# A change to a kernel

A Trainium2 kernel in Tile. Each change is traced through the code before it is run; then its result is given, and at the end why.

## The inputs

The reference program's inputs, by name, type and shape:

~~~text
L0_attn_hidden_states: float32 [16, 256, 128]
L0_attn_Wq: float32 [128, 128]
L0_attn_bq: float32 [128]
L0_attn_Wk: float32 [128, 128]
L0_attn_bk: float32 [128]
L0_attn_Wv: float32 [128, 128]
L0_attn_bv: float32 [128]
L0_attn_Wfq: float32 [128, 128]
L0_attn_bfq: float32 [128]
L0_attn_Wfk: float32 [128, 128]
L0_attn_bfk: float32 [128]
L0_ffn_norm_scale: float32 [128]
L0_ffn_gate_w: float32 [32, 128]
L0_ffn_gate_b: float32 [32]
L0_ffn_w1: float32 [32, 256, 128]
L0_ffn_b1: float32 [32, 256]
L0_ffn_w2: float32 [32, 128, 128]
L0_ffn_b2: float32 [32, 128]
~~~

## The kernel

This version passes the check below. Parts that the changes do not touch are left out, as marked.

~~~python
import math
from collections import deque
from contextlib import ExitStack
import concourse.bass as bass
import concourse.tile as tile
from concourse import mybir
from concourse.masks import make_identity
from concourse._compat import with_exitstack
F32 = mybir.dt.float32
BF16 = mybir.dt.bfloat16
U32 = mybir.dt.uint32
I32 = mybir.dt.int32
AF = mybir.ActivationFunctionType
ALU = mybir.AluOpType
AX = mybir.AxisListType
PE = mybir.EngineType.PE
POOL = mybir.EngineType.Pool
PSUM = bass.MemoryType.PSUM
DRAM = bass.MemoryType.DRAM
P = 128
NJ = 4
TB = NJ * P
SEQ = 2
GB = 4
GJ = GB * NJ
NE = 32
TOPK = 4
NH = 16
HD = 8
KVW = P + NH
EW = 3 * P
RB = 5
assert P * TOPK + NE * (RB - 1) == P * RB
BW = RB * P
BT = 25
RT = BT * RB
NT = (GJ * P + NE * (BT - 1)) // BT
NT = -(-NT // NJ) * NJ
NQ = NT // NJ
NB = NT * BT
LIMIT = 7.0
ALPHA = 1.702
EPS = 1e-5
SILU_LIMIT = ALPHA * LIMIT / (1.0 + math.exp(-ALPHA * LIMIT))
NONE = -1.0e38
ROUND = 8388608.0
# ... lines 47 to 69 left out
):
# ... lines 71 to 73 left out
    n_grp = n_blk // GB
    x_blk = x.rearrange("(b i p s) h -> b p i (s h)", i=SEQ, p=P, s=2)
    out_blk = out.rearrange("(b i p s) h -> b p i (s h)", i=SEQ, p=P, s=2)
    const = ctx.enter_context(tc.tile_pool(name="const", bufs=1))
    wpool = ctx.enter_context(tc.tile_pool(name="weights", bufs=1))
    grp = ctx.enter_context(tc.tile_pool(name="grp", bufs=2))
    tmp = ctx.enter_context(tc.tile_pool(name="tmp", bufs=2))
    small = ctx.enter_context(tc.tile_pool(name="small", bufs=2))
    ep = ctx.enter_context(tc.tile_pool(name="ep", bufs=2))
    dram = ctx.enter_context(tc.tile_pool(name="dram", bufs=1, space=DRAM))
    ps_h = ctx.enter_context(tc.tile_pool(name="ps_h", bufs=2, space=PSUM))
    ps_t = ctx.enter_context(tc.tile_pool(name="ps_t", bufs=1, space=PSUM))
    ps_o = ctx.enter_context(tc.tile_pool(name="ps_o", bufs=1, space=PSUM))
    ps_bg = ctx.enter_context(tc.tile_pool(name="ps_bg", bufs=4, space=PSUM))
    x_tiles = {}
    def load_x(b):
        xt = tmp.tile([P, NJ, P], F32, tag="rows", name=f"x_{b}", bufs=8)
        nc.sync.dma_start(xt.rearrange("p (i s) h -> p i (s h)", i=SEQ), x_blk[b])
        x_tiles[b] = xt
    for b in range(GB):
        load_x(b)
    def column(ap, name):
        t = const.tile([P, 1], F32, tag=name, name=name)
        nc.sync.dma_start(t, ap.rearrange("(p o) -> p o", o=1))
        return t
    def spread(ap, name, place=None):
        t = place
        if t is None:
            t = const.tile([P, ap.shape[0]], F32, tag=name, name=name)
        nc.sync.dma_start(t, ap.partition_broadcast(P))
        return t
    def square(ap, name, place=None):
        t = place
        if t is None:
            t = wpool.tile([P, P], F32, tag=name, name=name)
        nc.sync.dma_start(t, ap)
        return t
    ns_c = column(norm_scale, "ns_c")
    gate_sb = wpool.tile([P, NE], F32, tag="gate_sb", name="gate_sb")
    nc.sync.dma_start(gate_sb, gate_w)
    gb_s = spread(gate_b, "gb_s")
    b1_sb = tmp.tile([P, NE, 2], F32, tag="b1_sb", name="b1_sb", bufs=1)
    nc.sync.dma_start(b1_sb, b1)
    ident = const.tile([P, P], F32, tag="ident", name="ident")
    make_identity(nc, ident)
    def select(t, pattern, base, step):
        nc.gpsimd.affine_select(
            out=t, in_=t, compare_op=ALU.is_ge, fill=0.0,
            base=base, pattern=pattern, channel_multiplier=step,
        )
    upto_self = const.tile([P, 2, P], BF16, tag="upto_self", name="upto_self")
    nc.gpsimd.memset(upto_self, 1.0)
    select(upto_self[:, 0, :], [[1, P]], 0, -1)
    nc.vector.tensor_copy(upto_self[:, 1, :], ident)
    zero = tmp.tile([P, NJ * P], F32, tag="x1", name="zero", bufs=3)
    nc.gpsimd.memset(zero, 0.0)
    xs = [dram.tile([NB + GJ * P, BW], F32, tag=f"xs_{g}", name=f"xs_{g}") for g in range(n_grp)]
    ys = [dram.tile([NB, BW], F32, tag=f"ys_{g}", name=f"ys_{g}") for g in range(n_grp)]
    FILLS = NT // NJ // 2
    def cleared(g, pieces):
        part = NB * BW // P // (NT // NJ)
        rows = xs[g][0:NB, :].rearrange("n w -> (n w)").rearrange(
            "(p i c w) -> p i c w", p=P, i=FILLS, w=part
        )
        for i in pieces:
            nc.sync.dma_start(
                rows[:, i], zero[:, 0:part].unsqueeze(1).to_broadcast([P, 2, part])
            )
    w_sb = wpool.tile([P, NE, EW], F32, tag="w_sb", name="w_sb")
    for c in range(NE // 8):
        s = slice(c * 8, (c + 1) * 8)
        nc.sync.dma_start(w_sb[:, s, 0 : 2 * P], w1[:, s].rearrange("h e t f -> h e (t f)"))
    cleared(0, range(FILLS))
    for c in range(NE // 8):
        s = slice(c * 8, (c + 1) * 8)
        nc.sync.dma_start(w_sb[:, s, 2 * P : EW], w2[:, s])
    w_flat = w_sb.rearrange("p e c -> p (e c)")
    b2_sb = wpool.tile([P, P], F32, tag="b2_sb", name="b2_sb")
    for t in range(NJ):
        nc.sync.dma_start(b2_sb[t * NE : (t + 1) * NE, :], b2)
    banks = deque([(ps_bg, "bg")])
    def bank(name):
        pool, tag = banks[0]
        banks.rotate(-1)
        return pool.tile([P, TB], F32, tag=tag, name=name)
    wq_sb, wk_sb, wv_sb = square(wq, "wq_sb"), square(wk, "wk_sb"), square(wv, "wv_sb")
    fold_a, fold_b = (
        tmp.tile([P, RB, P], F32, tag="gt", name=f"fold_{i}", bufs=4) for i in range(2)
    )
    wfq_sb = square(wfq, "wfq_sb", fold_a[:, 0, :])
    wfk_sb = square(wfk, "wfk_sb", fold_a[:, 1, :])
    bq_c, bk_c = column(bq, "bq_c"), column(bk, "bk_c")
    bv_s = spread(bv, "bv_s", fold_a[:, 2, :])
    bfq_s = spread(bfq, "bfq_s", fold_a[:, 3, :])
    bfk_s = spread(bfk, "bfk_s", fold_a[:, 4, :])
    def transposed(src, name, pool=None, tag="bg"):
        width = src.shape[2]
        pt = (pool or ps_bg).tile([P, TB], F32, tag=tag, name=name)
        for j in range(NJ):
            nc.tensor.transpose(pt[:width, j * P : (j + 1) * P], src[:, j, :], ident)
        return pt
    less = fold_b[:, 0, :]
    nc.vector.tensor_scalar(less, ident, -1.0 / P, ns_c, ALU.add, ALU.mult)
    even = fold_b[:, 1, :]
    nc.gpsimd.memset(even, -1.0 / P)
    def folded(w, bias, chosen, name):
        width = bias.shape[1]
        pw = ps_h.tile([P, TB], F32, tag="ph", name=f"pw_{name}")[:, 0:width]
        nc.tensor.matmul(pw, less, w, start=True, stop=False)
        nc.tensor.matmul(pw, chosen, bias, start=False, stop=True)
        if len(w.shape) > 2:
            pw = pw.rearrange("p (e c) -> p e c", e=w.shape[1])
        nc.scalar.copy(w, pw)
    nc.vector.tensor_scalar(gb_s, gb_s, 1.0 / P, None, ALU.mult)
    folded(gate_sb, gb_s, ident, "gate")
    def fold_experts():
        for c in range(NE // 2):
            folded(
                w_sb[:, 2 * c : 2 * c + 2, 0 : 2 * P], b1_w.rearrange("p r f -> p (r f)"),
                pairs[c // (NE // 4)][:, c % (NE // 4), :], f"w{c}",
            )
        nc.vector.tensor_scalar(b2_sb, b2_sb, ALPHA, None, ALU.mult)
    def fold_attention():
        for w_a, b_a, w_b, b_b, name in (
            (wk_sb, bk_c, wfk_sb, bfk_s, "k"), (wq_sb, bq_c, wfq_sb, bfq_s, "q"),
        ):
            pw = ps_h.tile([P, TB], F32, tag="ph", name=f"pwa_{name}")
            nc.tensor.transpose(pw[:, 0:P], w_a, ident)
            c = small.tile([P, 1], F32, tag="wc", name=f"wc_{name}")
            nc.vector.tensor_reduce(c, pw[:, 0:P], AX.X, ALU.add)
            nc.vector.tensor_scalar(c, c, b_a, 1.0 / P, ALU.subtract, ALU.mult)
            wT = tmp.tile([P, P], F32, tag="wb", name=f"wT_{name}", bufs=1)
# ... lines 206 to 210 left out
        pw = ps_h.tile([P, TB], F32, tag="ph", name="pwa_v")
# ... lines 212 to 214 left out
        wv_b = tmp.tile([P, P], F32, tag="wb", name="wv_b", bufs=1)
        nc.vector.scalar_tensor_tensor(wv_b, bv_s, 1.0 / P, pw[:, 0:P], ALU.mult, ALU.add)
        nc.vector.tensor_tensor(wv_sb, wv_sb, wv_b, ALU.add)
    def moments(srcs, name):
        n = len(srcs) * NJ
        bufs = 2 if len(srcs) == 1 else 1
        stats = small.tile(
            [P, n, nc.vector.BN_STATS_DIM], F32, tag=f"stats{n}", name=f"st_{name}", bufs=bufs
        )
        mv = small.tile(
# ... lines 225 to 230 left out
    def inverse_root(v, y, t):
        nc.vector.tensor_scalar(
            t.bitcast(I32), v.bitcast(I32), 1, None, ALU.logical_shift_right
        )
        nc.vector.tensor_scalar(
            y.bitcast(I32), t.bitcast(I32), -1.0, float(0x5F3759DF), ALU.mult, ALU.add
        )
        for _ in range(3):
            nc.vector.scalar_tensor_tensor(t, y, -0.5, v, ALU.mult, ALU.mult)
            nc.vector.tensor_tensor(t, t, y, ALU.mult)
            nc.vector.scalar_tensor_tensor(y, t, 1.5, y, ALU.add, ALU.mult)
        return y
    def coefficients(srcs, name):
        mv = moments(srcs, name)
        mean, var = mv[:, :, 0], mv[:, :, 1]
        n = len(srcs) * NJ
        bufs = 2 if len(srcs) == 1 else 1
        def new(tag, k):
            return small.tile([P, k, n], F32, tag=f"{tag}{n}", name=f"{tag}_{name}", bufs=bufs)
        rr, it, co = new("rr", 2), new("it", 2), new("co", 4)
        ra = it[:, 0, :]
        nc.vector.tensor_scalar(rr[:, 0, :], var, EPS, None, ALU.add)
        nc.vector.reciprocal(ra, rr[:, 0, :])
        nc.vector.tensor_tensor(ra, ra, var, ALU.mult)
        nc.vector.tensor_scalar(rr[:, 1, :], ra, EPS, None, ALU.add)
        rr = inverse_root(rr, new("iy", 2), it)
        nc.vector.tensor_tensor(co[:, 0, :], rr[:, 0, :], rr[:, 1, :], ALU.mult)
        nc.vector.tensor_tensor(co[:, 1, :], co[:, 0, :], mean, ALU.mult)
        nc.vector.tensor_scalar(co[:, 1, :], co[:, 1, :], -1.0, 1.0, ALU.mult, ALU.add)
        nc.vector.tensor_scalar(co[:, 2, :], rr[:, 0, :], 0.5, 1.0, ALU.mult, ALU.add)
        nc.vector.scalar_tensor_tensor(
            co[:, 3, :], rr[:, 0, :], -0.5, mean, ALU.mult, ALU.mult
        )
        return co
    class Block:
        pass
    class Group:
        def __init__(self, g, name):
            self.g, self.name = g, name
            self.blocks = []
            self.n = grp.tile([P, GB], BF16, tag="n", name=f"n_{name}", bufs=3)
            self.row = grp.tile([P, 2, GJ], U32, tag="row", name=f"row_{name}", bufs=3)
        def held(self, b, tag, shape, dtype, bufs):
            t = grp.tile(shape, dtype, tag=tag, name=f"{tag}_{self.name}{b}", bufs=bufs)
            setattr(self.blocks[b], tag, t)
        def enter(self, b):
            self.blocks.append(Block())
            self.held(b, "tn", [P, NJ, P], F32, GB + 1)
            self.blocks[b].xr = dram.tile(
                [P, NJ * P], F32, tag=f"xr_{self.name}{b}", name=f"xr_{self.name}{b}"
            )
            self.held(b, "rank", [P, P], BF16, 2 * GB + 2)
            self.held(b, "combT", [P, P], F32, 2 * GB + 2)
            return self.blocks[b]
        def sort(self, b):
            self.held(b, "seg", [P, P], F32, 2 * GB + 2)
            self.held(b, "seg_b", [P, P], BF16, 2 * GB + 2)
            self.held(b, "off", [P, P], BF16, 2 * GB + 2)
            return self.blocks[b]
    def split(src, dtype, engine, tag, name, bufs=1):
        dst = tmp.tile([P, NJ, P], dtype, tag=tag, name=f"{tag}_{name}", bufs=bufs)
        if engine is nc.scalar:
            for t in range(NJ):
                engine.mul(dst[:, t, :], src, own[:, t : t + 1])
        else:
            engine.tensor_tensor(
                dst, src.unsqueeze(1).to_broadcast([P, NJ, P]),
                own.unsqueeze(2).to_broadcast([P, NJ, P]), ALU.mult,
            )
        return dst
    def route(st, src, b, co):
        name = f"{st.name}{b}"
        k = st.enter(b)
        tn = k.tn
        for j in range(NJ):
            nc.vector.tensor_scalar(
                tn[:, j, :], src[:, j, :], co[:, 0, j : j + 1], co[:, 1, j : j + 1],
                ALU.mult, ALU.add,
            )
        yield
        pt = transposed(tn, f"pt_{name}")
        tT = tmp.tile([P, TB], F32, tag="cols", name=f"tT_{name}", bufs=6)
        nc.scalar.copy(tT, pt)
        xr = tmp.tile([P, NJ, P], F32, tag="xr", name=f"xr_{name}", bufs=3)
        for j in range(NJ):
            nc.scalar.activation(
                xr[:, j, :], src[:, j, :], AF.Identity, scale=co[:, 2, j : j + 1],
                bias=co[:, 3, j : j + 1],
            )
        nc.scalar.dma_start(k.xr, xr.rearrange("p j h -> p (j h)"))
        yield
        pgate = bank(f"pgate_{name}").rearrange("p (j e) -> p j e", j=NJ)
        for j in range(NJ):
            nc.tensor.matmul(
                pgate[:, j, 0:NE], tT[:, j * P : (j + 1) * P], gate_sb, start=True, stop=True
            )
        g = small.tile([P, NJ, NE + TOPK], F32, tag="gates", name=f"gates_{name}")
        nc.gpsimd.memset(g[:, :, NE:], NONE)
        nc.scalar.copy(g[:, :, 0:NE], pgate[:, :, 0:NE])
        yield
        v8 = small.tile([P, NJ, 8], F32, tag="v8", name=f"v8_{name}")
        left = small.tile([P, NJ, NE + TOPK], F32, tag="left", name=f"left_{name}")
# ... lines 333 to 337 left out
        m = small.tile([P, NJ, NE], BF16, tag="m", name=f"m_{name}")
        nc.vector.tensor_tensor(m, left[:, :, 0:NE], g[:, :, 0:NE], ALU.not_equal)
        comb = small.tile([P, NJ, NE], F32, tag="comb", name=f"comb_{name}")
# ... lines 341 to 350 left out
        n = small.tile([P, 1], F32, tag="n32", name=f"n32_{name}")
# ... lines 352 to 355 left out
        mT = small.tile([P, P], BF16, tag="mT", name=f"mT_{name}")
# ... lines 357 to 359 left out
        ws = small.tile([P, NJ], F32, tag="ws", name=f"ws_{name}")
        nc.vector.tensor_reduce(ws, comb, AX.X, ALU.add)
        nc.vector.reciprocal(ws, ws)
        nc.vector.tensor_scalar(ws, ws, 0.5 / ALPHA, None, ALU.mult)
        nc.vector.tensor_tensor(
            comb, comb, ws.unsqueeze(2).to_broadcast([P, NJ, NE]), ALU.mult
        )
        yield
        pc = bank(f"pc_{name}")
        nc.tensor.transpose(pc[:, 0:P], comb.rearrange("p j e -> p (j e)"), ident)
        nc.scalar.copy(k.combT, pc[:, 0:P])
        yield
    scattered = {}
    def dispatch(st):
        name, n = st.name, st.n
        nx = small.tile([P, GB + 1], BF16, tag="nx", name=f"nx_{name}")
        nc.vector.memset(nx[:, 0:1], 0.0)
        with nc.allow_low_precision("whole numbers up to 128"):
            for b in range(GB):
                nc.vector.tensor_tensor(
                    nx[:, b + 1 : b + 2], nx[:, b : b + 1], n[:, b : b + 1], ALU.add
                )
        pq = bank(f"pq_{name}")
        nc.tensor.matmul(pq[:, 0:GB], tri, n, start=True, stop=True)
        nc.tensor.matmul(pq[:, 8 : 8 + GB], same, nx[:, 0:GB], start=True, stop=False)
        nc.tensor.matmul(pq[:, 8 : 8 + GB], late, n, start=False, stop=True)
        nc.tensor.matmul(pq[:, 16:18], same, nx[:, GB - 1 : GB + 1], start=True, stop=True)
        lo = small.tile([P, GB], F32, tag="lo", name=f"lo_{name}")
        hi = small.tile([P, GB], F32, tag="hi", name=f"hi_{name}")
        at = small.tile([P, GB], F32, tag="at", name=f"at_{name}")
        nc.vector.tensor_copy(lo, pq[:, 0:GB])
        nc.vector.tensor_tensor(hi, lo, n, ALU.add)
        nc.vector.tensor_tensor(at, pq[:, 8 : 8 + GB], lo, ALU.subtract)
        nt = small.tile([P, 2], F32, tag="nt", name=f"nt_{name}")
        nc.vector.tensor_scalar(
            nt, pq[:, 16:18], 1.0 / BT, (BT - 1) / (2.0 * BT), ALU.mult, ALU.add
        )
        nt_b = small.tile([P, 2], BF16, tag="nt_b", name=f"nt_b_{name}")
        with nc.allow_low_precision("whole numbers up to 32"):
            nc.vector.tensor_scalar(nt_b, nt, ROUND, ROUND, ALU.add, ALU.subtract)
        pf = bank(f"pf_{name}")
        for c in range(2):
            nc.tensor.matmul(
                pf[:, 2 * c : 2 * c + 2], first_exp[:, c, :], nt_b, start=True, stop=True
            )
        f = small.tile([P, 4], F32, tag="f", name=f"f_{name}")
        nc.vector.tensor_copy(f, pf[:, 0:4])
        nc.vector.scalar_tensor_tensor(
            at, f[:, 1:2].to_broadcast([P, GB]), float(BT), at, ALU.mult, ALU.add
        )
        pick = small.tile([P, GB, 2 * NJ], F32, tag="pick", name=f"pick_{name}")
        nc.vector.tensor_copy(pick[:, :, NJ:], own.unsqueeze(1).to_broadcast([P, GB, NJ]))
        nc.vector.tensor_tensor(
            pick[:, :, 0:NJ], at.unsqueeze(2).to_broadcast([P, GB, NJ]),
            own.unsqueeze(1).to_broadcast([P, GB, NJ]), ALU.mult,
        )
        yield
        past = small.tile([NE, NT], BF16, tag="past", name=f"past_{name}")
        nc.vector.tensor_scalar(past, iota_f[:NE, 0:NT], f[:NE, 3:4], None, ALU.is_ge)
        pex = bank(f"pex_{name}")
        nc.tensor.matmul(pex[:, 0:NT], ones[:NE, :], past, start=True, stop=True)
        st.at_w = small.tile([P, NT], I32, tag="at_w", name=f"at_w_{name}")
        ex = small.tile([P, NT], F32, tag="ex", name=f"ex_{name}")
        nc.vector.tensor_scalar(ex, pex[:, 0:NT], float(NE - 1), None, ALU.min)
        nc.vector.tensor_scalar(st.at_w, ex, float(EW), None, ALU.mult)
        yield
        sc = []
        for b in range(GB):
            js = slice(b * NJ, (b + 1) * NJ)
            k = st.sort(b)
            seg = k.seg
            nc.vector.tensor_scalar(seg, iota_f, lo[:, b : b + 1], None, ALU.is_ge)
            nc.vector.scalar_tensor_tensor(
                seg, iota_f, hi[:, b : b + 1], seg, ALU.is_lt, ALU.mult
            )
            nc.vector.scalar_tensor_tensor(
                k.off, iota_f, lo[:, b : b + 1], seg, ALU.subtract, ALU.mult
            )
            nc.scalar.copy(k.seg_b, seg)
            pi = bank(f"pi_{name}{b}")
            nc.tensor.matmul(pi[:, 0 : 2 * NJ], seg, pick[:, b, :], start=True, stop=True)
            num = small.tile([P, 2, NJ], F32, tag="num", name=f"num_{name}{b}")
            nc.vector.tensor_scalar(num[:, 0, :], pi[:, 0:NJ], self_f, None, ALU.add)
# ... lines 443 to 455 left out
            for t in range(NJ):
                j = b * NJ + t
                o = tmp.tile([P, RB, P], F32, tag="o", name=f"o_{name}{j}")
                nc.vector.tensor_tensor(
                    o, pa[:, t, :].unsqueeze(1).to_broadcast([P, RB, P]),
                    place.unsqueeze(2).to_broadcast([P, RB, P]), ALU.is_equal,
                )
                s = tmp.tile([P, RB, P], F32, tag="s", name=f"s_{name}{j}", bufs=3)
                p0 = bank(f"p0_{name}{j}").rearrange("p (r h) -> p r h", h=P)
                p1 = bank(f"p1_{name}{j}")
                for r in range(RB):
                    nc.tensor.matmul(
                        p0[:, r, :] if r < 4 else p1[:, 0:P], o[:, r, :], k.tn[:, t, :],
                        start=True, stop=True,
                    )
                nc.scalar.copy(s[:, 0:4, :], p0)
                nc.scalar.copy(s[:, 4, :], p1[:, 0:P])
                ins = nc.gpsimd.indirect_dma_start(
                    out=xs[st.g][:, :],
                    out_offset=bass.IndirectOffsetOnAxis(ap=st.row[:, 1, j : j + 1], axis=0),
                    in_=s.rearrange("p r h -> p (r h)"),
                    in_offset=None,
                )
                for other in sc:
                    tc.declare_no_dep(
                        ins.ins, other.ins, reason="blocks of a group are all different"
                    )
                sc.append(ins)
                yield
        scattered[name] = sc
    def loaded(tab, q, engine, top):
        _, vals = nc.values_load_multi_w_load_instructions(
            tab[0:1, q * NJ : (q + 1) * NJ], engines=[engine],
            min_val=0, max_val=top, skip_runtime_bounds_check_because="made on the chip from at most NE - 1",
        )
        return vals
    def experts(st, beside):
        name, g = st.name, st.g
        xs_q = xs[g][0:NB, :].rearrange("(q j n) (r h) -> q j (n r) h", j=NJ, n=BT, r=RB)
        ys_q = ys[g].rearrange("(q j n) (r h) -> q j (n r) h", j=NJ, n=BT, r=RB)
        xT, w1_q, hw = {}, {}, {}
        parts = slice(0, RT // 16 * 16), slice(RT // 16 * 16, RT)
        def enter(q):
            xq = ep.tile([RT, NJ, P], F32, tag="xq", name=f"xq_{name}_{q}", bufs=2)
            for rows in parts:
                nc.sync.dma_start(xq[rows], xs_q[q].rearrange("j m h -> m j h")[rows])
            at = loaded(st.at_w, q, POOL, (NE - 1) * EW)
            w1_q[q] = []
            for c in range(2):
                w = ep.tile([P, 2, 2 * P], F32, tag="w1", name=f"w1_{name}_{q}_{c}", bufs=5)
                for s in range(2):
                    nc.gpsimd.tensor_copy(
                        w[:, s, :], w_flat[:, bass.ds(at[2 * c + s], 2 * P)]
                    )
                w1_q[q].append(w)
            pt = ps_t.tile([P, NJ, P], F32, tag="tp", name=f"pxT_{name}_{q}")
            for t in range(NJ):
                nc.tensor.transpose(pt[:, t, 0:RT], xq[:, t, :], ident[:RT, :RT])
            xT[q] = ep.tile([P, NJ, RT], F32, tag="xT", name=f"xT_{name}_{q}")
            nc.scalar.copy(xT[q], pt[:, :, 0:RT])
        def first(q):
            a = ep.tile([P, NJ, RT], F32, tag="a", name=f"a_{name}_{q}")
            lin = ep.tile([P, NJ, RT], F32, tag="lin", name=f"lin_{name}_{q}", bufs=1)
            x_q, w_q = xT.pop(q), w1_q.pop(q)
            for c in range(2):
                ph = ps_h.tile([P, 2, 2, P], F32, tag="ph", name=f"ph_{name}_{q}_{c}")
# ... lines 522 to 535 left out
        def second(q):
            at = loaded(st.at_w, q, PE, (NE - 1) * EW)
            hT = hw.pop(q)
            po = ps_o.tile([P, NJ, P], F32, tag="po", name=f"po_{name}_{q}")
# ... lines 540 to 544 left out
            yq = ep.tile([RT, NJ, P], F32, tag="yq", name=f"yq_{name}_{q}", bufs=2)
# ... lines 546 to 557 left out
    def combined(st, b, tag):
# ... lines 559 to 562 left out
        xr = tmp.tile([P, NJ, P], F32, tag="xr", name=f"xri_{name}", bufs=3)
        nc.sync.dma_start(xr.rearrange("p j h -> p (j h)"), k.xr)
        got = []
        for t in range(NJ):
            j = b * NJ + t
            gt = tmp.tile([P, RB, P], F32, tag="gt", name=f"gt_{st.name}{j}", bufs=4)
# ... lines 569 to 575 left out
        def flat(a):
            return a.rearrange("p t c -> p (t c)")
# ... lines 578 to 581 left out
        wb = tmp.tile([P, NJ * P], F32, tag="wb", name=f"wb_{name}", bufs=1)
# ... lines 583 to 585 left out
        for i in range(2):
            ts = slice(2 * i * P, 2 * (i + 1) * P)
            u = tmp.tile([P, RB, 2, P], F32, tag="u", name=f"u_{name}{i}", bufs=2)
# ... lines 589 to 601 left out
        r = tmp.tile([P, NJ, P], F32, tag=tag, name=f"{tag}_{name}", bufs=3)
        nc.vector.tensor_tensor(r, pu, xr, ALU.add)
        yield r
    def logits(hT, w, name):
        pl = bank(f"plog_{name}").rearrange("p (j e) -> p j e", j=NJ)
        for j in range(NJ):
            nc.tensor.matmul(pl[:, j, :], hT[:, j * P : (j + 1) * P], w, start=True, stop=True)
        nm = small.tile([P, NJ], F32, tag="nm", name=f"nm_{name}", bufs=4)
        nc.vector.tensor_reduce(nm, pl, AX.X, ALU.max, negate=True)
        return pl, nm
    def exponentials(pl, nm, name, sums):
        z = tmp.tile([P, NJ, P], F32, tag="rows", name=f"z_{name}", bufs=8)
        for j in range(NJ):
            nc.scalar.activation(
                z[:, j, :], pl[:, j, :], AF.Exp, bias=nm[:, j : j + 1],
                accum_out=None if sums is None else sums[:, j : j + 1],
            )
        return z
    def attention(x1, name):
        mv = moments([x1], f"a{name}")
        rs = small.tile([P, NJ], F32, tag="rs", name=f"rs_{name}")
        sh = small.tile([P, NJ], F32, tag="sh", name=f"sh_{name}")
# ... lines 624 to 628 left out
        h = tmp.tile([P, NJ, P], F32, tag="rows", name=f"h_{name}", bufs=8)
# ... lines 630 to 636 left out
        hT = tmp.tile([P, TB], F32, tag="cols", name=f"hT_{name}", bufs=6)
        nc.scalar.copy(hT, ph)
        yield
        zs = small.tile([P, NJ], F32, tag="zs", name=f"zs_{name}")
# ... lines 641 to 653 left out
        v = tmp.tile([P, NJ, KVW], F32, tag="v", name=f"v_{name}", bufs=2)
# ... lines 655 to 666 left out
        kv = tmp.tile([P, SEQ, KVW], F32, tag="kv", name=f"kv_{name}")
# ... lines 668 to 671 left out
        pq = transposed(q, f"pq_{name}")
        qT = tmp.tile([P, TB], F32, tag="cols", name=f"qT_{name}", bufs=6)
        nc.scalar.copy(qT, pq)
        yield
        x2 = tmp.tile([P, NJ, P], F32, tag="rows", name=f"x2_{name}", bufs=8)
        for i in range(SEQ):
# ... lines 678 to 684 left out
            rd = small.tile([P, 2, NH], F32, tag="rd", name=f"rd_{name}_{i}")
# ... lines 686 to 695 left out
        yield x2
    waiting = deque()
    def step(n=1):
        for _ in range(n):
            while waiting:
                try:
                    next(waiting[0])
                    break
                except StopIteration:
                    waiting.popleft()
    def finish():
        while waiting:
            step()
    first = [Group(g, f"f{g}") for g in range(n_grp)]
    last = {}
    def staggered(chains, gap, most=2):
        chains = deque(chains)
        going = deque()
        while chains or going:
            if chains and len(going) < most and (not going or going[-1][1] >= gap):
                going.append([chains.popleft(), 0])
            for c in list(going):
                try:
                    next(c[0])
                    c[1] += 1
                    yield
                except StopIteration:
                    going.remove(c)
    def routes(g, gap, most):
        srcs = []
        for b in range(GB):
            if g > 0:
                load_x(g * GB + b)
            srcs.append(x_tiles.pop(g * GB + b))
        co = coefficients(srcs, f"f{g}")
        yield
        def block(b):
            if g > 0:
                cleared(g, range(b * FILLS // GB, (b + 1) * FILLS // GB))
            yield from route(first[g], srcs[b], b, co[:, :, b * NJ : (b + 1) * NJ])
        yield from staggered((block(b) for b in range(GB)), gap, most)
    def enter(g):
        yield from routes(g, 2, 2)
        yield from dispatch(first[g])
    def middle(g):
        last[g] = Group(g, f"l{g}")
        def block(b):
            for x1 in combined(first[g], b, "x1"):
                yield
            for x2 in attention(x1, f"{g}{b}"):
                yield
            yield from route(last[g], x2, b, coefficients([x2], f"l{g}{b}"))
        yield from staggered((block(b) for b in range(GB)), 12)
        yield from dispatch(last[g])
    def leave(g):
        def block(b):
            for y in combined(last[g], b, "x1"):
                yield
            nc.sync.dma_start(
                out_blk[g * GB + b], y.rearrange("p (i s) h -> p i (s h)", i=SEQ)
            )
            yield
        yield from staggered((block(b) for b in range(GB)), 3)
    banks.extend([(ps_bg, "bg"), (ps_o, "po"), (ps_bg, "bg"), (ps_bg, "bg"), (ps_t, "tp")])
    nc.vector.tensor_scalar(b1_sb[:, :, 1], b1_sb[:, :, 1], 1.0, None, ALU.add)
    pb1 = bank("pb1")
    nc.tensor.transpose(pb1[: 2 * NE, 0:P], b1_sb.rearrange("p e t -> p (e t)"), ident)
    b1_t = tmp.tile([2 * NE, P], F32, tag="wb", name="b1_t", bufs=1)
    nc.vector.tensor_scalar(b1_t, pb1[: 2 * NE, 0:P], 1.0 / P, None, ALU.mult)
    part = const.tile([2 * NE, 4], F32, tag="part", name="part")
    nc.vector.tensor_reduce(
        part, ident[: 2 * NE, 0 : 2 * NE].rearrange("p (c r) -> p r c", r=4), AX.X, ALU.add
    )
    pair = const.tile([2 * NE, NE // 2], F32, tag="pair", name="pair")
    nc.vector.tensor_reduce(
        pair, ident[: 2 * NE, 0 : 2 * NE].rearrange("p (c r) -> p c r", r=4), AX.X, ALU.add
    )
    b1_w = tmp.tile([2 * NE, 4, P], F32, tag="comb4", name="b1_w", bufs=2)
    nc.gpsimd.tensor_tensor(
        b1_w, b1_t.unsqueeze(1).to_broadcast([2 * NE, 4, P]),
        part.unsqueeze(2).to_broadcast([2 * NE, 4, P]), ALU.mult,
    )
    pairs = []
    for i in range(2):
        pr = tmp.tile([2 * NE, NE // 4, P], F32, tag="u", name=f"pairs_{i}", bufs=2)
        nc.gpsimd.tensor_copy(
            pr,
            pair[:, i * NE // 4 : (i + 1) * NE // 4].unsqueeze(2).to_broadcast(
                [2 * NE, NE // 4, P]
            ),
        )
        pairs.append(pr)
    waiting.append(routes(0, 1, GB))
    finish()
    iota_f = const.tile([P, P], F32, tag="iota_f", name="iota_f")
    iota_u = fold_b[:, 2, :].bitcast(U32)
    nc.gpsimd.iota(iota_u, pattern=[[1, P]], base=0, channel_multiplier=0)
    nc.vector.tensor_copy(iota_f, iota_u)
    place = const.tile([P, RB], F32, tag="place", name="place")
    nc.vector.tensor_scalar(place, iota_f[:, 0:RB], 1.0, None, ALU.add)
    self_f = const.tile([P, 1], F32, tag="self_f", name="self_f")
    spare = const.tile([P, GJ], F32, tag="spare", name="spare")
    self_u = const.tile([P, 1], U32, tag="self_u", name="self_u")
    nc.gpsimd.iota(self_u, pattern=[[0, 1]], base=0, channel_multiplier=1)
    nc.vector.tensor_copy(self_f, self_u)
    nc.vector.tensor_scalar(spare, iota_f[:, 0:GJ], float(P), float(NB), ALU.mult, ALU.add)
    ones = const.tile([P, P], BF16, tag="ones", name="ones")
    nc.gpsimd.memset(ones, 1.0)
    tri = const.tile([P, P], BF16, tag="tri", name="tri")
    same = const.tile([P, P], BF16, tag="same", name="same")
    late = const.tile([P, P], BF16, tag="late", name="late")
    first_exp = const.tile([P, 2, P], BF16, tag="first_exp", name="first_exp")
    nc.gpsimd.memset(tri, 1.0)
    nc.gpsimd.memset(same, 0.0)
    nc.gpsimd.memset(late, 0.0)
    nc.gpsimd.memset(first_exp, 1.0)
    tri_v = tri.rearrange("p (t e) -> p t e", t=NJ)
    select(tri_v, [[NE, NJ], [1, NE]], -1, -1)
    select(tri_v, [[-NE, NJ], [0, NE]], 0, 1)
    for t in range(NJ):
        for u in range(NJ):
            nc.gpsimd.affine_select(
                out=same[:, t * NE : (t + 1) * NE], in_=same[:, t * NE : (t + 1) * NE],
                compare_op=ALU.not_equal, fill=1.0,
                base=-u * NE, pattern=[[-1, NE]], channel_multiplier=1,
            )
            if u < t:
                nc.gpsimd.affine_select(
                    out=late[:, t * NE : (t + 1) * NE], in_=late[:, t * NE : (t + 1) * NE],
                    compare_op=ALU.not_equal, fill=1.0,
                    base=-u * NE, pattern=[[-1, NE]], channel_multiplier=1,
                )
    for c in range(2):
        v = first_exp[:, c, :].rearrange("p (t e) -> p t e", t=NJ)
        select(v, [[0, NJ], [1, NE]], c - 1, -1)
    own = const.tile([P, NJ], F32, tag="own", name="own")
    nc.gpsimd.memset(own, 1.0)
    select(own, [[-NE, NJ]], 0, 1)
    select(own, [[NE, NJ]], NE - 1, -1)
    minus = const.tile([P, NJ, P], BF16, tag="minus", name="minus")
    nc.vector.tensor_scalar(
        minus, own.unsqueeze(2).to_broadcast([P, NJ, P]), -float(RB), None, ALU.mult
    )
    mask = const.tile([P, KVW], F32, tag="mask", name="mask")
    nc.gpsimd.memset(mask, 1.0)
    for part, inner in ((mask[:, 0:P], HD), (mask[:, P:KVW], 1)):
        nc.gpsimd.affine_select(
            out=part, in_=part, compare_op=ALU.is_ge, fill=0.0,
            base=0, pattern=[[-HD, NH], [0, inner]], channel_multiplier=1,
        )
        nc.gpsimd.affine_select(
            out=part, in_=part, compare_op=ALU.is_ge, fill=0.0,
            base=HD - 1, pattern=[[HD, NH], [0, inner]], channel_multiplier=-1,
        )
    waiting.append(dispatch(first[0]))
    finish()
    fold_experts()
    banks.clear()
    banks.append((ps_bg, "bg"))
    fold_attention()
    beside = [enter(1), middle(0), middle(1), leave(0)]
    steps = [2, 5, 5, 2]
    for i in range(2 * n_grp):
        waiting.append(beside[i])
        experts(first[i] if i < n_grp else last[i - n_grp], lambda: step(steps[i]))
        finish()
    waiting.append(leave(1))
    finish()
_PRE = "L0_attn_"
_FFN = "L0_ffn_"
_OUT = (16, 256, 128)
def _laid_out(np, inputs):
    def get(name):
        return np.asarray(inputs[name])
# ... lines 870 to 891 left out
def kernel(**inputs):
# ... lines 893 to 899 left out
    for name, a in _laid_out(_np, inputs).items():
        a = _np.ascontiguousarray(a)
        arrays[f"in_{name}_dram"] = a
        args.append(
            nc.dram_tensor(
# ... lines 905 to 908 left out
    args.append(
        nc.dram_tensor("out_0_dram", (n * s, h), _mybir.dt.float32, kind="ExternalOutput").ap()
# ... lines 911 to 916 left out
~~~

## The check

Each version is built for the chip and then run in the instruction-level simulator with its race detector on. The run must end, and the outputs must be finite and agree with the reference within bounds. A version can fail by a data race, a semaphore race, a deadlock, NaN or inf, wrong values, a read of memory that it has not written, or a refusal by the build. The simulator fills memory that was never written with NaN and refuses most reads of bytes that still belong to an earlier tile. Tile gives a tile its slot at its first write; tiles of one tag take their slots in the order in which the code first writes them, while other ready work may be reordered; a deadlock over slots is found when the kernel is built. The race detector takes semaphore waits and drains, with what follows from them, as order. Queue order serves between TensorE's matmuls and transposes, except in the row-tile case below; on another engine it does not order a compute instruction's write after an earlier compute instruction's read, whatever the distance. It also counts as data races, when nothing orders them, two engines on one PSUM bank and 32-partition quadrant, reads included; two matmuls from different row tiles of one tiling mode into one bank and quadrant; and two Pool instructions in which different Q7 cores both read or both write the same 16 partitions, the cores being counted from each operand's start partition. A wait on an engine's compute instruction covers its earlier compute instructions. Most reads of SBUF or PSUM bytes last written under another tensor's name are refused, padding included.

## Change 1, to the kernel above

~~~diff
--- before.py
+++ after.py
@@ -90,8 +90,6 @@
         xt = tmp.tile([P, NJ, P], F32, tag="rows", name=f"x_{b}", bufs=8)
         nc.sync.dma_start(xt.rearrange("p (i s) h -> p i (s h)", i=SEQ), x_blk[b])
         x_tiles[b] = xt
-    for b in range(GB):
-        load_x(b)
     def column(ap, name):
         t = const.tile([P, 1], F32, tag=name, name=name)
         nc.sync.dma_start(t, ap.rearrange("(p o) -> p o", o=1))
@@ -112,8 +110,12 @@
     gate_sb = wpool.tile([P, NE], F32, tag="gate_sb", name="gate_sb")
     nc.sync.dma_start(gate_sb, gate_w)
     gb_s = spread(gate_b, "gb_s")
+    for b in range(GB):
+        load_x(b)
     b1_sb = tmp.tile([P, NE, 2], F32, tag="b1_sb", name="b1_sb", bufs=1)
     nc.sync.dma_start(b1_sb, b1)
+    fold_b = tmp.tile([P, RB, P], F32, tag="gt", name="fold_b", bufs=4)
+    zero = tmp.tile([P, RB, P], F32, tag="gt", name="zero", bufs=4)
     ident = const.tile([P, P], F32, tag="ident", name="ident")
     make_identity(nc, ident)
     def select(t, pattern, base, step):
@@ -121,61 +123,93 @@
             out=t, in_=t, compare_op=ALU.is_ge, fill=0.0,
             base=base, pattern=pattern, channel_multiplier=step,
         )
+    less = fold_b[:, 0, :]
+    nc.vector.tensor_scalar(less, ident, -1.0 / P, ns_c, ALU.add, ALU.mult)
+    even = fold_b[:, 1, :]
+    nc.gpsimd.memset(even, -1.0 / P)
     upto_self = const.tile([P, 2, P], BF16, tag="upto_self", name="upto_self")
     nc.gpsimd.memset(upto_self, 1.0)
     select(upto_self[:, 0, :], [[1, P]], 0, -1)
     nc.vector.tensor_copy(upto_self[:, 1, :], ident)
-    zero = tmp.tile([P, NJ * P], F32, tag="x1", name="zero", bufs=3)
+    iota_f = const.tile([P, P], F32, tag="iota_f", name="iota_f")
+    iota_u = fold_b[:, 2, :].bitcast(U32)
+    nc.gpsimd.iota(iota_u, pattern=[[1, P]], base=0, channel_multiplier=0)
+    nc.vector.tensor_copy(iota_f, iota_u)
+    place = const.tile([P, RB], F32, tag="place", name="place")
+    nc.vector.tensor_scalar(place, iota_f[:, 0:RB], 1.0, None, ALU.add)
+    self_f = const.tile([P, 1], F32, tag="self_f", name="self_f")
+    spare = const.tile([P, GJ], F32, tag="spare", name="spare")
+    self_u = fold_b[:, 4, 0:1].bitcast(U32)
+    nc.gpsimd.iota(self_u, pattern=[[0, 1]], base=0, channel_multiplier=1)
+    nc.vector.tensor_copy(self_f, self_u)
+    nc.vector.tensor_scalar(spare, iota_f[:, 0:GJ], float(P), float(NB), ALU.mult, ALU.add)
+    FREE = (NB - GJ * -(-P * TOPK // RB)) // P
+    assert (NB - GJ * -(-P * TOPK // RB)) % P == 0
+    step_f = const.tile([P, FREE], F32, tag="step_f", name="step_f")
+    nc.vector.tensor_scalar(step_f, iota_f[:, 0:FREE], float(P), None, ALU.mult)
+    place_f = const.tile([P, FREE], F32, tag="place_f", name="place_f")
+    nc.vector.tensor_scalar(place_f, step_f, self_f, None, ALU.add)
+    ones = const.tile([P, P], BF16, tag="ones", name="ones")
+    nc.gpsimd.memset(ones, 1.0)
+    tri = const.tile([P, P], BF16, tag="tri", name="tri")
+    same = const.tile([P, P], BF16, tag="same", name="same")
+    late = const.tile([P, P], BF16, tag="late", name="late")
+    first_exp = const.tile([P, 2, P], BF16, tag="first_exp", name="first_exp")
+    nc.gpsimd.memset(tri, 1.0)
+    expert = fold_b[:, 3, 0:NE]
+    nc.vector.tensor_reduce(
+        expert, ident.rearrange("p (t e) -> p e t", t=NJ), AX.X, ALU.add
+    )
+    for t in (same, late):
+        nc.vector.tensor_copy(
+            t.rearrange("p (t e) -> p t e", t=NJ),
+            expert.unsqueeze(1).to_broadcast([P, NJ, NE]),
+        )
+    nc.gpsimd.memset(first_exp, 1.0)
+    tri_v = tri.rearrange("p (t e) -> p t e", t=NJ)
+    select(tri_v, [[NE, NJ], [1, NE]], -1, -1)
+    select(tri_v, [[-NE, NJ], [0, NE]], 0, 1)
+    select(late.rearrange("p (t e) -> p t e", t=NJ), [[NE, NJ], [0, NE]], -1, -1)
+    for c in range(2):
+        v = first_exp[:, c, :].rearrange("p (t e) -> p t e", t=NJ)
+        select(v, [[0, NJ], [1, NE]], c - 1, -1)
+    own = const.tile([P, NJ], F32, tag="own", name="own")
+    nc.gpsimd.memset(own, 1.0)
+    select(own, [[-NE, NJ]], 0, 1)
+    select(own, [[NE, NJ]], NE - 1, -1)
     nc.gpsimd.memset(zero, 0.0)
     xs = [dram.tile([NB + GJ * P, BW], F32, tag=f"xs_{g}", name=f"xs_{g}") for g in range(n_grp)]
     ys = [dram.tile([NB, BW], F32, tag=f"ys_{g}", name=f"ys_{g}") for g in range(n_grp)]
-    FILLS = NT // NJ // 2
-    def cleared(g, pieces):
-        part = NB * BW // P // (NT // NJ)
-        rows = xs[g][0:NB, :].rearrange("n w -> (n w)").rearrange(
-            "(p i c w) -> p i c w", p=P, i=FILLS, w=part
-        )
-        for i in pieces:
-            nc.sync.dma_start(
-                rows[:, i], zero[:, 0:part].unsqueeze(1).to_broadcast([P, 2, part])
-            )
     w_sb = wpool.tile([P, NE, EW], F32, tag="w_sb", name="w_sb")
     for c in range(NE // 8):
         s = slice(c * 8, (c + 1) * 8)
         nc.sync.dma_start(w_sb[:, s, 0 : 2 * P], w1[:, s].rearrange("h e t f -> h e (t f)"))
-    cleared(0, range(FILLS))
-    for c in range(NE // 8):
-        s = slice(c * 8, (c + 1) * 8)
-        nc.sync.dma_start(w_sb[:, s, 2 * P : EW], w2[:, s])
-    w_flat = w_sb.rearrange("p e c -> p (e c)")
     b2_sb = wpool.tile([P, P], F32, tag="b2_sb", name="b2_sb")
     for t in range(NJ):
         nc.sync.dma_start(b2_sb[t * NE : (t + 1) * NE, :], b2)
-    banks = deque([(ps_bg, "bg")])
-    def bank(name):
-        pool, tag = banks[0]
-        banks.rotate(-1)
-        return pool.tile([P, TB], F32, tag=tag, name=name)
     wq_sb, wk_sb, wv_sb = square(wq, "wq_sb"), square(wk, "wk_sb"), square(wv, "wv_sb")
-    fold_a, fold_b = (
-        tmp.tile([P, RB, P], F32, tag="gt", name=f"fold_{i}", bufs=4) for i in range(2)
-    )
+    fold_a = tmp.tile([P, RB, P], F32, tag="gt", name="fold_a", bufs=4)
     wfq_sb = square(wfq, "wfq_sb", fold_a[:, 0, :])
     wfk_sb = square(wfk, "wfk_sb", fold_a[:, 1, :])
     bq_c, bk_c = column(bq, "bq_c"), column(bk, "bk_c")
     bv_s = spread(bv, "bv_s", fold_a[:, 2, :])
     bfq_s = spread(bfq, "bfq_s", fold_a[:, 3, :])
     bfk_s = spread(bfk, "bfk_s", fold_a[:, 4, :])
+    for c in range(NE // 8):
+        s = slice(c * 8, (c + 1) * 8)
+        nc.sync.dma_start(w_sb[:, s, 2 * P : EW], w2[:, s])
+    w_flat = w_sb.rearrange("p e c -> p (e c)")
+    banks = deque([(ps_bg, "bg")])
+    def bank(name):
+        pool, tag = banks[0]
+        banks.rotate(-1)
+        return pool.tile([P, TB], F32, tag=tag, name=name)
     def transposed(src, name, pool=None, tag="bg"):
         width = src.shape[2]
         pt = (pool or ps_bg).tile([P, TB], F32, tag=tag, name=name)
         for j in range(NJ):
             nc.tensor.transpose(pt[:width, j * P : (j + 1) * P], src[:, j, :], ident)
         return pt
-    less = fold_b[:, 0, :]
-    nc.vector.tensor_scalar(less, ident, -1.0 / P, ns_c, ALU.add, ALU.mult)
-    even = fold_b[:, 1, :]
-    nc.gpsimd.memset(even, -1.0 / P)
     def folded(w, bias, chosen, name):
         width = bias.shape[1]
         pw = ps_h.tile([P, TB], F32, tag="ph", name=f"pw_{name}")[:, 0:width]
@@ -311,13 +345,6 @@
         pt = transposed(tn, f"pt_{name}")
         tT = tmp.tile([P, TB], F32, tag="cols", name=f"tT_{name}", bufs=6)
         nc.scalar.copy(tT, pt)
-        xr = tmp.tile([P, NJ, P], F32, tag="xr", name=f"xr_{name}", bufs=3)
-        for j in range(NJ):
-            nc.scalar.activation(
-                xr[:, j, :], src[:, j, :], AF.Identity, scale=co[:, 2, j : j + 1],
-                bias=co[:, 3, j : j + 1],
-            )
-        nc.scalar.dma_start(k.xr, xr.rearrange("p j h -> p (j h)"))
         yield
         pgate = bank(f"pgate_{name}").rearrange("p (j e) -> p j e", j=NJ)
         for j in range(NJ):
@@ -369,8 +396,16 @@
         nc.tensor.transpose(pc[:, 0:P], comb.rearrange("p j e -> p (j e)"), ident)
         nc.scalar.copy(k.combT, pc[:, 0:P])
         yield
+        xr = tmp.tile([P, NJ, P], F32, tag="xr", name=f"xr_{name}", bufs=3)
+        for j in range(NJ):
+            nc.scalar.activation(
+                xr[:, j, :], src[:, j, :], AF.Identity, scale=co[:, 2, j : j + 1],
+                bias=co[:, 3, j : j + 1],
+            )
+        nc.scalar.dma_start(k.xr, xr.rearrange("p j h -> p (j h)"))
+        yield
     scattered = {}
-    def dispatch(st):
+    def dispatch(st, clear=False):
         name, n = st.name, st.n
         nx = small.tile([P, GB + 1], BF16, tag="nx", name=f"nx_{name}")
         nc.vector.memset(nx[:, 0:1], 0.0)
@@ -390,13 +425,18 @@
         nc.vector.tensor_copy(lo, pq[:, 0:GB])
         nc.vector.tensor_tensor(hi, lo, n, ALU.add)
         nc.vector.tensor_tensor(at, pq[:, 8 : 8 + GB], lo, ALU.subtract)
-        nt = small.tile([P, 2], F32, tag="nt", name=f"nt_{name}")
+        nt = small.tile([P, 1], F32, tag="nt", name=f"nt_{name}")
         nc.vector.tensor_scalar(
-            nt, pq[:, 16:18], 1.0 / BT, (BT - 1) / (2.0 * BT), ALU.mult, ALU.add
+            nt, pq[:, 17:18], 1.0 / BT, (BT - 1) / (2.0 * BT), ALU.mult, ALU.add
         )
         nt_b = small.tile([P, 2], BF16, tag="nt_b", name=f"nt_b_{name}")
-        with nc.allow_low_precision("whole numbers up to 32"):
-            nc.vector.tensor_scalar(nt_b, nt, ROUND, ROUND, ALU.add, ALU.subtract)
+        with nc.allow_low_precision("whole numbers up to 82"):
+            nc.vector.tensor_scalar(
+                nt_b[:, 0:1], nt, ROUND, ROUND, ALU.add, ALU.subtract
+            )
+            nc.vector.scalar_tensor_tensor(
+                nt_b[:, 1:2], nt_b[:, 0:1], float(BT), pq[:, 17:18], ALU.mult, ALU.subtract
+            )
         pf = bank(f"pf_{name}")
         for c in range(2):
             nc.tensor.matmul(
@@ -405,7 +445,7 @@
         f = small.tile([P, 4], F32, tag="f", name=f"f_{name}")
         nc.vector.tensor_copy(f, pf[:, 0:4])
         nc.vector.scalar_tensor_tensor(
-            at, f[:, 1:2].to_broadcast([P, GB]), float(BT), at, ALU.mult, ALU.add
+            at, f[:, 0:1].to_broadcast([P, GB]), float(BT), at, ALU.mult, ALU.add
         )
         pick = small.tile([P, GB, 2 * NJ], F32, tag="pick", name=f"pick_{name}")
         nc.vector.tensor_copy(pick[:, :, NJ:], own.unsqueeze(1).to_broadcast([P, GB, NJ]))
@@ -415,7 +455,7 @@
         )
         yield
         past = small.tile([NE, NT], BF16, tag="past", name=f"past_{name}")
-        nc.vector.tensor_scalar(past, iota_f[:NE, 0:NT], f[:NE, 3:4], None, ALU.is_ge)
+        nc.vector.tensor_scalar(past, iota_f[:NE, 0:NT], f[:NE, 2:3], None, ALU.is_ge)
         pex = bank(f"pex_{name}")
         nc.tensor.matmul(pex[:, 0:NT], ones[:NE, :], past, start=True, stop=True)
         st.at_w = small.tile([P, NT], I32, tag="at_w", name=f"at_w_{name}")
@@ -424,6 +464,40 @@
         nc.vector.tensor_scalar(st.at_w, ex, float(EW), None, ALU.mult)
         yield
         sc = []
+        def scatter(index, rows):
+            ins = nc.gpsimd.indirect_dma_start(
+                out=xs[st.g][:, :],
+                out_offset=bass.IndirectOffsetOnAxis(ap=index, axis=0),
+                in_=rows.rearrange("p r h -> p (r h)"),
+                in_offset=None,
+            )
+            for other in sc:
+                tc.declare_no_dep(
+                    ins.ins, other.ins, reason="blocks of a group are all different"
+                )
+            sc.append(ins)
+        if clear:
+            from_f = small.tile([NE, FREE], F32, tag="from_f", name=f"from_f_{name}", bufs=1)
+            nc.vector.tensor_scalar(
+                from_f, step_f[:NE], -1.0, f[:NE, 1:2], ALU.mult, ALU.add
+            )
+            begun = tmp.tile([NE, FREE, P], BF16, tag="o", name=f"begun_{name}")
+            nc.vector.tensor_tensor(
+                begun, iota_f[:NE].unsqueeze(1).to_broadcast([NE, FREE, P]),
+                from_f.unsqueeze(2).to_broadcast([NE, FREE, P]), ALU.is_ge,
+            )
+            pz = bank(f"pz_{name}")[:, 0 : 2 * FREE].rearrange("p (k c) -> p k c", c=2)
+            for k in range(FREE):
+                nc.tensor.matmul(pz[:, k, :], begun[:, k, :], nt_b[:NE], start=True, stop=True)
+            free = small.tile([P, FREE], F32, tag="free", name=f"free_{name}", bufs=1)
+            nc.vector.scalar_tensor_tensor(
+                free, pz[:, :, 0], float(BT), place_f, ALU.mult, ALU.add
+            )
+            free_u = small.tile([P, FREE], U32, tag="free_u", name=f"free_u_{name}", bufs=1)
+            nc.vector.tensor_tensor(free_u, free, pz[:, :, 1], ALU.subtract)
+            for k in range(FREE):
+                scatter(free_u[:, k : k + 1], zero)
+            yield
         for b in range(GB):
             js = slice(b * NJ, (b + 1) * NJ)
             k = st.sort(b)
@@ -470,17 +544,7 @@
                     )
                 nc.scalar.copy(s[:, 0:4, :], p0)
                 nc.scalar.copy(s[:, 4, :], p1[:, 0:P])
-                ins = nc.gpsimd.indirect_dma_start(
-                    out=xs[st.g][:, :],
-                    out_offset=bass.IndirectOffsetOnAxis(ap=st.row[:, 1, j : j + 1], axis=0),
-                    in_=s.rearrange("p r h -> p (r h)"),
-                    in_offset=None,
-                )
-                for other in sc:
-                    tc.declare_no_dep(
-                        ins.ins, other.ins, reason="blocks of a group are all different"
-                    )
-                sc.append(ins)
+                scatter(st.row[:, 1, j : j + 1], s)
                 yield
         scattered[name] = sc
     def loaded(tab, q, engine, top):
@@ -730,13 +794,11 @@
         co = coefficients(srcs, f"f{g}")
         yield
         def block(b):
-            if g > 0:
-                cleared(g, range(b * FILLS // GB, (b + 1) * FILLS // GB))
             yield from route(first[g], srcs[b], b, co[:, :, b * NJ : (b + 1) * NJ])
         yield from staggered((block(b) for b in range(GB)), gap, most)
     def enter(g):
         yield from routes(g, 2, 2)
-        yield from dispatch(first[g])
+        yield from dispatch(first[g], True)
     def middle(g):
         last[g] = Group(g, f"l{g}")
         def block(b):
@@ -771,14 +833,12 @@
         pair, ident[: 2 * NE, 0 : 2 * NE].rearrange("p (c r) -> p c r", r=4), AX.X, ALU.add
     )
     b1_w = tmp.tile([2 * NE, 4, P], F32, tag="comb4", name="b1_w", bufs=2)
-    nc.gpsimd.tensor_tensor(
-        b1_w, b1_t.unsqueeze(1).to_broadcast([2 * NE, 4, P]),
-        part.unsqueeze(2).to_broadcast([2 * NE, 4, P]), ALU.mult,
-    )
+    for r in range(4):
+        nc.scalar.mul(b1_w[:, r, :], b1_t, part[:, r : r + 1])
     pairs = []
     for i in range(2):
         pr = tmp.tile([2 * NE, NE // 4, P], F32, tag="u", name=f"pairs_{i}", bufs=2)
-        nc.gpsimd.tensor_copy(
+        nc.scalar.copy(
             pr,
             pair[:, i * NE // 4 : (i + 1) * NE // 4].unsqueeze(2).to_broadcast(
                 [2 * NE, NE // 4, P]
@@ -787,51 +847,6 @@
         pairs.append(pr)
     waiting.append(routes(0, 1, GB))
     finish()
-    iota_f = const.tile([P, P], F32, tag="iota_f", name="iota_f")
-    iota_u = fold_b[:, 2, :].bitcast(U32)
-    nc.gpsimd.iota(iota_u, pattern=[[1, P]], base=0, channel_multiplier=0)
-    nc.vector.tensor_copy(iota_f, iota_u)
-    place = const.tile([P, RB], F32, tag="place", name="place")
-    nc.vector.tensor_scalar(place, iota_f[:, 0:RB], 1.0, None, ALU.add)
-    self_f = const.tile([P, 1], F32, tag="self_f", name="self_f")
-    spare = const.tile([P, GJ], F32, tag="spare", name="spare")
-    self_u = const.tile([P, 1], U32, tag="self_u", name="self_u")
-    nc.gpsimd.iota(self_u, pattern=[[0, 1]], base=0, channel_multiplier=1)
-    nc.vector.tensor_copy(self_f, self_u)
-    nc.vector.tensor_scalar(spare, iota_f[:, 0:GJ], float(P), float(NB), ALU.mult, ALU.add)
-    ones = const.tile([P, P], BF16, tag="ones", name="ones")
-    nc.gpsimd.memset(ones, 1.0)
-    tri = const.tile([P, P], BF16, tag="tri", name="tri")
-    same = const.tile([P, P], BF16, tag="same", name="same")
-    late = const.tile([P, P], BF16, tag="late", name="late")
-    first_exp = const.tile([P, 2, P], BF16, tag="first_exp", name="first_exp")
-    nc.gpsimd.memset(tri, 1.0)
-    nc.gpsimd.memset(same, 0.0)
-    nc.gpsimd.memset(late, 0.0)
-    nc.gpsimd.memset(first_exp, 1.0)
-    tri_v = tri.rearrange("p (t e) -> p t e", t=NJ)
-    select(tri_v, [[NE, NJ], [1, NE]], -1, -1)
-    select(tri_v, [[-NE, NJ], [0, NE]], 0, 1)
-    for t in range(NJ):
-        for u in range(NJ):
-            nc.gpsimd.affine_select(
-                out=same[:, t * NE : (t + 1) * NE], in_=same[:, t * NE : (t + 1) * NE],
-                compare_op=ALU.not_equal, fill=1.0,
-                base=-u * NE, pattern=[[-1, NE]], channel_multiplier=1,
-            )
-            if u < t:
-                nc.gpsimd.affine_select(
-                    out=late[:, t * NE : (t + 1) * NE], in_=late[:, t * NE : (t + 1) * NE],
-                    compare_op=ALU.not_equal, fill=1.0,
-                    base=-u * NE, pattern=[[-1, NE]], channel_multiplier=1,
-                )
-    for c in range(2):
-        v = first_exp[:, c, :].rearrange("p (t e) -> p t e", t=NJ)
-        select(v, [[0, NJ], [1, NE]], c - 1, -1)
-    own = const.tile([P, NJ], F32, tag="own", name="own")
-    nc.gpsimd.memset(own, 1.0)
-    select(own, [[-NE, NJ]], 0, 1)
-    select(own, [[NE, NJ]], NE - 1, -1)
     minus = const.tile([P, NJ, P], BF16, tag="minus", name="minus")
     nc.vector.tensor_scalar(
         minus, own.unsqueeze(2).to_broadcast([P, NJ, P]), -float(RB), None, ALU.mult
@@ -847,7 +862,7 @@
             out=part, in_=part, compare_op=ALU.is_ge, fill=0.0,
             base=HD - 1, pattern=[[HD, NH], [0, inner]], channel_multiplier=-1,
         )
-    waiting.append(dispatch(first[0]))
+    waiting.append(dispatch(first[0], True))
     finish()
     fold_experts()
     banks.clear()
~~~

### Trace

1. Hunks in order.
 - `load_x` calls move after `gb_s`.
 - `fold_b` and `zero` become `gt` tiles (bufs=4); `zero` leaves tag `x1`.
 - The constants move up. `same`/`late` come from `expert`, and `step_f`/`place_f` [P, FREE] are new.
 - `cleared` and `FILLS` go. The w2 loads and `bank` move, and `fold_a` is alone.
 - In `route` the `xr` part moves to the end.
 - `dispatch(st, clear)`: `nt` has one column, `nt_b` holds tiles and free blocks, the `f` columns are renumbered, `scatter` is a helper, and a clear section writes zeros to `xs` by indirect DMA.
 - `b1_w` and `pairs` go to ScalarE.

2. Constants. NT = (2048 + 32·24)//25 = 112, already a multiple of 4. NB = 2800. ceil(512/5) = 103, so 16·103 = 1648, 2800 − 1648 = 1152, and FREE = 9. The assert holds.

3. Are `same` and `late` equal to the old ones? `expert[p,e]` sums ident over t, giving 1 where p%32 == e, which is what the four u fills gave. `late` keeps 32t − 1 − p >= 0, that is p < 32t, or u < t. Both are equal.

4. Columns of `f`. `first_exp[:, 0]` keeps p < e and `first_exp[:, 1]` keeps p <= e. With `nt_b` = (tiles, free), `f[:,0]` is tiles before e, `f[:,1]` free before e, `f[:,2]` tiles up to e. `at` uses 0, `past` uses 2, `from_f` uses 1. The old columns 1 and 3 were the same totals, so this is consistent. Free per expert is at most 24 and tiles at most 82, both exact in BF16. The subtraction has one PSUM input, `pq[:,17:18]`, which VectorE allows.

5. Which rows do the zeros reach? For r = 128k + p, `begun` marks each e with free-before-e <= r. `pz` sums tiles and free over these, and the row is r + 25·tiles − free. For an expert with free blocks this walks its tail. Past the last expert it is r + N, where N is the group's total of real blocks (25·tiles − free = N). With N = 1648 the last row is 1151 + 1648 = 2799, so rows 0..2799 are covered exactly. With N = 2048 the last row is 3199, under the 4848 rows of `xs`. There is no out-of-bounds access and no unwritten row below NB.

6. Where N > 1648, do the excess zeros land on rows that something else writes? They go to NB .. NB + N − 1649. `spare` is `iota*P + NB`, one column for each j, and `xs` has GJ·P extra rows. That gives tile j the rows NB + 128j + p for its unused blocks. The lines forming `st.row` are partly left out, but the constant and the size fit only that layout. In a tile, `lo`/`hi` are prefix sums over experts, so unused blocks are p >= n_j.

7. Example: 512 choices over 32 experts average 16 each, near 3.6 blocks each, so n_j is near 115 and N near 1840. The excess rows are NB .. NB+191. Tile j=0 sends p = 115..127 to NB+115 .. NB+127. Zero scatter k=8 has r = 1024..1151, so its rows are r + 1840 = NB+64 .. NB+191. The overlap is NB+115 .. NB+127, and tile j=1 (from NB+243) is clear of it. Routing so skewed that N − 1648 stays at or below n_0 would avoid it.

8. Does anything order those two DMAs? `scatter` calls `tc.declare_no_dep(ins.ins, other.ins, ...)` for every earlier member of `sc`, and the clears are now in `sc`. Formerly `cleared` was a plain DMA outside `sc`, touching only rows 0..NB−1. Tile j=0 waits for `s` and `st.row`, neither of which k=8 writes. Both issue from Pool, and the Trainium skill's DMA page says two DMAs through one engine are not ordered; only the completion semaphore is an order. No printed line waits on k=8 before j=0. A wait for reuse of a DMA semaphore could exist by chance, but no printed line shows one. The reason string "all different" no longer holds.

9. Remaining: `gt` slots. First writes in code order are `less` (fold_b), `zero`, then the fold_a DMAs. `zero` is last read in `enter(1)`; `combined` first asks for `gt` in `middle(0)`, after that `finish()`. Three of four slots are held and all their readers come earlier in the code, so no cycle shows.

10. `begun` in tag `o`: 9·128·2 = 2304 bytes, below 2560, and written on 32 partitions before `begun[:, k, :]` reads the same 32. `pz` uses 18 columns of one bank tile. VectorE reads it after the matmuls through tracked dependencies.

11. `iota_u` and `self_u` are views of `fold_b`, each written by iota before its copy. `self_f` is written before `place_f`. `b1_w` on ScalarE takes `part[:, r:r+1]` as its scale, per partition, all from partition 0. The `pairs` copies read a broadcast SBUF view.

12. `xr` at the end of `route` keeps `src` and `co` longer. At most two chains run in `middle`, and a third starts only when one ends, so two `co` buffers suffice. With about four `rows` tiles per block, eight slots hold.

13. Growth in SBUF is five small tiles of 36 bytes, less `self_u`.

14. Weighing: arithmetic, slots and operands close. The open fault is step 8: zero scatter k=8 and block scatter j=0 write the same spare rows of `xs` with the dependency waived. Nothing reads those rows, so values would stay right; a detector that follows real row indices would report it. It depends on the routing and on the unprinted index lines. A data race on DRAM is the forecast, with a pass as the alternative.

Verdict before the run: it fails with a data race (chance of passing: 42 in 100).

### Result

The version failed with a data race.

~~~text
RaceCondition: Single-core race (core 0)
WRITE(xs_0_151) without proper synchronization with prior op WRITE(xs_0_151) that updates DMASW0_49 to 32, but this WRITE only waited on DMASW0_49 >= 16. Both are SDMA packets (numbered per (queue, engine) ring, over the whole run, in the order their producers registered them): prior is packet #8 on SWDGE queue 0 (qPoolDynamic) engine 4; current is packet #9 on SWDGE queue 0 (qPoolDynamic) engine 13: different SDMA engines of one queue, and nothing but a waited semaphore orders packets across engines. Remedy: wait the earlier DMA's semaphore before issuing the later one, or keep every packet o [cut]
Prior Instruction I-609 :  PL DMACopy wait:S[DMASW0_49]>=16 out=[dt.float32@xs_0_151_set:[[640, 4848], [1, 640]]] in=[dt.float32@zero_104_set:[[640, 128], [1, 640]], dt.uint32@free_u_f0_581_set+8:[[9, 128], [1, 1]], R[Pool_last_index_607]] queue=qPoolDynamic mode=Copy oob_is_err=True cce_op=AluOpType.bypass single_packet=False ant_dge_precooked=False  update:S[DMASW0_49]+=16
Current Instruction I-649 :  PL DMACopy wait:S[Activation_49]>=59 out=[dt.float32@xs_0_151_set:[[640, 4848], [1, 640]]] in=[dt.float32@s_f00_637_set:[[640, 128], [1, 640]], dt.uint32@row_f0_191_set+16:[[32, 128], [1, 1]], R[Pool_last_index_647]] queue=qPoolDynamic mode=Copy oob_is_err=True cce_op=AluOpType.bypass single_packet=False ant_dge_precooked=False  update:S[DMASW1_49]+=16
~~~

## Why change 1 failed

Another version passed the same check. Against the failing version:

~~~diff
--- before.py
+++ after.py
@@ -137,14 +137,15 @@
     nc.vector.tensor_copy(iota_f, iota_u)
     place = const.tile([P, RB], F32, tag="place", name="place")
     nc.vector.tensor_scalar(place, iota_f[:, 0:RB], 1.0, None, ALU.add)
+    FREE = (NB - GJ * -(-P * TOPK // RB)) // P
+    assert (NB - GJ * -(-P * TOPK // RB)) % P == 0
+    SPARE = NB + FREE * P - (NB - GJ * P)
     self_f = const.tile([P, 1], F32, tag="self_f", name="self_f")
     spare = const.tile([P, GJ], F32, tag="spare", name="spare")
     self_u = fold_b[:, 4, 0:1].bitcast(U32)
     nc.gpsimd.iota(self_u, pattern=[[0, 1]], base=0, channel_multiplier=1)
     nc.vector.tensor_copy(self_f, self_u)
-    nc.vector.tensor_scalar(spare, iota_f[:, 0:GJ], float(P), float(NB), ALU.mult, ALU.add)
-    FREE = (NB - GJ * -(-P * TOPK // RB)) // P
-    assert (NB - GJ * -(-P * TOPK // RB)) % P == 0
+    nc.vector.tensor_scalar(spare, iota_f[:, 0:GJ], float(P), float(SPARE), ALU.mult, ALU.add)
     step_f = const.tile([P, FREE], F32, tag="step_f", name="step_f")
     nc.vector.tensor_scalar(step_f, iota_f[:, 0:FREE], float(P), None, ALU.mult)
     place_f = const.tile([P, FREE], F32, tag="place_f", name="place_f")
@@ -178,7 +179,7 @@
     select(own, [[-NE, NJ]], 0, 1)
     select(own, [[NE, NJ]], NE - 1, -1)
     nc.gpsimd.memset(zero, 0.0)
-    xs = [dram.tile([NB + GJ * P, BW], F32, tag=f"xs_{g}", name=f"xs_{g}") for g in range(n_grp)]
+    xs = [dram.tile([SPARE + GJ * P, BW], F32, tag=f"xs_{g}", name=f"xs_{g}") for g in range(n_grp)]
     ys = [dram.tile([NB, BW], F32, tag=f"ys_{g}", name=f"ys_{g}") for g in range(n_grp)]
     w_sb = wpool.tile([P, NE, EW], F32, tag="w_sb", name="w_sb")
     for c in range(NE // 8):
~~~

`scatter` waives order among all members of `sc`: `tc.declare_no_dep(ins.ins, other.ins, ...)`. The zero scatters are now members. Zero block r goes to row r + 25·tiles − free, so beyond the last expert to r + N, with N the real blocks. FREE·P = 1152 zero rows exactly fill what the N real blocks leave of rows 0..2799 only when N = 1648; otherwise they run on to N + 1151, past NB − 1 = 2799. `spare` starts at NB too, so unused blocks of tile j take NB + 128j + p (likely; the `st.row` lines are left out).

The message names the pair: `free_u` at +8 is k = 8, and `row` at +16 of 32 is j = 0. I-649 waits only on `S[Activation_49]>=59`, while I-609 raises DMASW0_49 to 32.

The rule, in the message and the DMA page: only a waited completion semaphore orders packets across SDMA engines.

Both hunks cure it: SPARE = 2800 + 1152 − 752 = 3200, above the last zero row, 3199 at N = 2048, and `xs` grows to 3200 + 2048 = 5248 rows. The waiver is then true.

In the passing kernel `cleared` wrote rows 0..NB−1 only, as plain DMAs outside `sc`.

On a chip the order would be equally open, but the printed read `xs[g][0:NB, :]` never reaches those rows, so only the checker objects (not run).

The trace in hindsight. The forecast was right. Steps 5 to 8 decided it: the zeros overrun NB, the spare rows begin at NB, and `declare_no_dep` drops the order. Recounted: NT 112, NB 2800, FREE 9, and at N = 1840 an overlap of NB+115 .. NB+127. The named pair, k = 8 and j = 0, is the one in the message. Step 1 slips in one word: `fold_b` already had tag `gt` and is only moved and renamed. Step 6 rested on the left-out `st.row` lines, and step 7 on an estimated N; the reported pair bears both out. Step 8's doubt about a chance wait for semaphore reuse is settled: DMASW0_49 was reused by I-609 itself, and I-649 waited on no later value. Step 12's count of `rows` tiles rests on left-out lines; the passing version shows no trouble there.

To carry over. When a new indirect DMA joins a set whose mutual order is waived with `declare_no_dep`, compute the largest row it can write over all data-dependent counts and check it against every other member's rows, spare rows included.
